# A change to a kernel

A Trainium2 kernel in raw Bass. Each change is traced through the code before it is run; then its result is given, and at the end why.

## The inputs

From the reference program:

~~~python
kernel_name = 'mk_dlrm_tower_d1_rec_r8_f6bb90'
~~~

The reference program's inputs, by name, type and shape:

~~~text
r_dense_output: float32 [2048, 128]
ids: int32 [2048, 26]
tbl_0: float32 [1000, 128]
tbl_1: float32 [12500, 128]
tbl_2: float32 [1000, 128]
tbl_3: float32 [125000, 128]
tbl_4: float32 [1250, 128]
tbl_5: float32 [1000, 128]
tbl_6: float32 [1000, 128]
tbl_7: float32 [12500, 128]
tbl_8: float32 [1000, 128]
tbl_9: float32 [1000, 128]
tbl_10: float32 [1250, 128]
tbl_11: float32 [12500, 128]
tbl_12: float32 [1000, 128]
tbl_13: float32 [12500, 128]
tbl_14: float32 [1000, 128]
tbl_15: float32 [1250, 128]
tbl_16: float32 [1000, 128]
tbl_17: float32 [1000, 128]
tbl_18: float32 [1250, 128]
tbl_19: float32 [1000, 128]
tbl_20: float32 [1000, 128]
tbl_21: float32 [1000, 128]
tbl_22: float32 [12500, 128]
tbl_23: float32 [1000, 128]
tbl_24: float32 [1250, 128]
tbl_25: float32 [1000, 128]
W_top1: float32 [607, 512]
b_top1: float32 [512]
W_top2: float32 [512, 256]
b_top2: float32 [256]
W_top3: float32 [256, 1]
~~~

## The kernel

This version passes the check below.

~~~python
import concourse.bass as bass
from concourse import mybir
from contextlib import ExitStack
TILE, TILES, QUADS = 128, 2, 4
ONE_HOT = 8
def dlrm_tower_kernel(nc, dense, ids, ids_hot, tables, tables_hot, w_top1, b_top1, w_top2, b_top2, w_top3, out):
    fp32 = mybir.dt.float32
    fp32r = mybir.dt.float32r
    i32 = mybir.dt.int32
    ALU = mybir.AluOpType
    ACT = mybir.ActivationFunctionType
    P = 128
    D = dense.shape[1]
    B = dense.shape[0]
    NX = len(tables_hot)
    NGV = len(tables) + 1
    F = NGV + NX
    J, Q = QUADS, 32
    N = P * TILES
    R = TILES * Q
    U = B // N
    GROUPS = [range(g, min(g + 4, NGV)) for g in range(0, NGV, 4)]
    NG = len(GROUPS)
    QB = 16
    NP = F * (F - 1) // 2
    ZC = 3
    ZP = NP // ZC
    OFF = [f * (F - 1) - f * (f - 1) // 2 for f in range(F)]
    H1, H2 = w_top1.shape[1], w_top2.shape[1]
    M1, M2 = H1 // P, H2 // P
    V = tables_hot[0].shape[0]
    VC = 8
    VP = V // VC
    T_STEPS = [(0, 1), (2, 3), (4,)]
    ORDER = [("V", 0), ("T", (0, 2)), ("O", 0), ("V", 1), ("O", 1), ("V", 2), ("G", (0, 0)), ("C", (0, 0)), ("Z", 0), ("O", 2),
             ("G", (0, 1)), ("C", (0, 1)), ("T", (1, 0)), ("L1", 0), ("T", (1, 1)), ("O", 3), ("T", (1, 2)), ("L1", 1),
             ("O", 4), ("D", 0), ("G", (1, 0)), ("C", (1, 0)), ("L2", 0), ("O", 5), ("L2", 1), ("T", (0, 0)), ("O", 6),
             ("T", (0, 1)), ("G", (1, 1)), ("C", (1, 1)), ("O", 7), ("L3", 0)]
    FIRST = [("O", 0), ("G", (0, 0)), ("C", (0, 0)), ("W", 0), ("G", (0, 1)), ("C", (0, 1)), ("T", (1, 0)), ("O", 1),
             ("W", 1), ("T", (1, 1)), ("O", 2), ("W", 2), ("T", (1, 2)), ("O", 3), ("G", (1, 0)), ("C", (1, 0)), ("O", 4),
             ("W", 3), ("G", (1, 1)), ("C", (1, 1)), ("O", 5), ("D", 0), ("T", (0, 0)), ("O", 6), ("T", (0, 1)), ("O", 7)]
    LAST = [("T", (0, 2)), ("V", 0), ("G", (0, 0)), ("V", 1), ("V", 2), ("C", (0, 0)), ("G", (0, 1)), ("Z", 0),
            ("C", (0, 1)), ("T", (1, 0)), ("L1", 0), ("L1", 1), ("T", (1, 1)), ("D", 0), ("T", (1, 2)), ("L2", 0),
            ("G", (1, 0)), ("C", (1, 0)), ("L2", 1), ("G", (1, 1)), ("C", (1, 1)), ("L3", 0)]
    T_FIRST = [2, 5, 7]
    assert NX % 2 == 0 and NX == 8 and TILES * NG % 2 == 0 and NP % ZC == 0 and V == VC * VP
    assert M1 == 4 and M2 == 2 and U * N == B and U > 3
    VB = 3
    VF = [range(f, min(f + 2 * VB, F - 1)) for f in range(0, F - 1, 2 * VB)]
    assert F % 2 == 1
    V_STEPS = [(0, 1), (2, 3), (4,)]
    Z0 = len(VF)
    Z_BATCHES = [(0, 1), (2,)]
    L10 = Z0 + 2
    L11, L20 = L10 + 1, L10 + 2
    L30 = L20 + 2
    NB = L30 + 1
    LAST_V = [range(0, 6), range(6, 12), range(12, 18), range(18, F - 1)]
    LAST_SHARE = [(0, 2), (1, 3)]
    assert NB % 2 == 0 and Z0 == 5
    LAST_Z_AFTER = [(1, 0), (1, 1), (2, 2)]
    assert OFF[LAST_V[1][0]] >= ZP and OFF[LAST_V[2][0]] >= 2 * ZP
    ctx = ExitStack()
    with ctx:
        def sb_(name, shape, dt=fp32):
            return ctx.enter_context(nc.sbuf_tensor(name, shape, dt))
        def sem(name):
            return ctx.enter_context(nc.semaphore(name))
        idx = [sb_(f"idx{s}", [P, NGV - 1], i32) for s in range(2)]
        emb = [sb_(f"emb{s}", [P, NGV, D]) for s in range(2)]
        embT = sb_("embT", [P, TILES, P * F + 32 - F])
        hotT = sb_("hotT", [P, NX, N])
        idx_hot = sb_("idx_hot", [P, NX, N], i32)
        row_i = sb_("row_i", [P, VC], i32)
        less_row = sb_("less_row", [P, 1])
        row = sb_("row", [P, VC])
        hot = [sb_(f"hot{s}", [VP, VC, N], fp32r) for s in range(2)]
        tab_hi = sb_("tab_hi", [VP, NX, VC, D], fp32r)
        tab_lo = sb_("tab_lo", [VP, NX, VC, D], fp32r)
        denseT = sb_("denseT", [P, J, R])
        dense_hi = sb_("dense_hi", [P, N], fp32r)
        dense_lo = sb_("dense_lo", [P, N], fp32r)
        gram = sb_("gram", [P, F, R])
        pairs = sb_("pairs", [R, J, NP])
        pairs_hi = sb_("pairs_hi", [ZP, ZC, N], fp32r)
        pairs_lo = sb_("pairs_lo", [ZP, ZC, N], fp32r)
        h1 = sb_("h1", [P, M1, N])
        h1_hi = sb_("h1_hi", [P, M1, N], fp32r)
        h1_lo = sb_("h1_lo", [P, M1, N], fp32r)
        h2 = sb_("h2", [P, M2, N])
        S0 = NGV - VC
        stage = [h1[:, :, :].rearrange("p m n -> p (m n)"), gram[:, :, :].rearrange("p f r -> p (f r)")[:, 0:M1 * N],
                 embT[:, 1, NX * N:NX * N + VC * D], emb[1][:, S0:NGV, :].rearrange("p f d -> p (f d)"),
                 h2[:, :, :].rearrange("p m n -> p (m n)")]
        assert VC * D <= M1 * N <= F * R and NX * N + VC * D <= P * F and H1 <= M2 * N
        first_hot = embT[:, 1, 0:NX * N].rearrange("p (x n) -> p x n", n=N)
        y = sb_("y", [P, U * TILES])
        wz_hi = sb_("wz_hi", [ZP, ZC, H1], fp32r)
        wz_lo = sb_("wz_lo", [ZP, ZC, H1], fp32r)
        wd = sb_("wd", [P, H1])
        wd_hi = sb_("wd_hi", [P, H1], fp32r)
        wd_lo = sb_("wd_lo", [P, H1], fp32r)
        w2_hi = sb_("w2_hi", [P, M1, H2], fp32r)
        w2_lo = sb_("w2_lo", [P, M1, H2], fp32r)
        w3 = sb_("w3", [P, M2])
        b1 = sb_("b1", [P, M1])
        b2 = sb_("b2", [P, M2])
        ident = sb_("ident", [P, P])
        def bank(name):
            return ctx.enter_context(nc.psum_tensor(name, [P, 512], fp32))
        tp = [bank(f"tp{i}") for i in range(2)]
        op = bank("op")
        ip = bank("ip")
        gp = [bank(f"gp{i}") for i in range(2)]
        wp = [bank(f"wp{i}") for i in range(2)]
        s_ident = sem("s_ident")
        s_zero = sem("s_zero")
        s_pad = sem("s_pad")
        s_rowi = sem("s_rowi")
        s_less_row = sem("s_less_row")
        s_row = sem("s_row")
        s_stage = [sem(f"s_stage{s}") for s in range(5)]
        s_hi = sem("s_hi")
        s_lo = sem("s_lo")
        s_wd = sem("s_wd")
        s_small = sem("s_small")
        s_idx = [sem(f"s_idx{s}") for s in range(2)]
        s_dense = [sem(f"s_dense{s}") for s in range(2)]
        s_emb = [[sem(f"s_emb{s}_{g}") for g in range(NG)] for s in range(2)]
        s_idx_hot = [sem(f"s_idx_hot{i}") for i in range(NX // 2)]
        first_float = sem("first_float")
        ip_full = sem("ip_full")
        hot_made = sem("hot_made")
        op_full = sem("op_full")
        op_free = sem("op_free")
        hot_moved = sem("hot_moved")
        tp_full = [sem(f"tp_full{b}") for b in range(2)]
        tp_free = [sem(f"tp_free{b}") for b in range(2)]
        gp_full = [sem(f"gp_full{b}") for b in range(2)]
        gp_free = [sem(f"gp_free{b}") for b in range(2)]
        wp_full = [sem(f"wp_full{b}") for b in range(2)]
        wp_free = [sem(f"wp_free{b}") for b in range(2)]
        dense_hi_done = sem("dense_hi_done")
        h1_half = sem("h1_half")
        dense_cut = sem("dense_cut")
        pairs_cut = sem("pairs_cut")
        h1_cut = sem("h1_cut")
        h1_done = sem("h1_done")
        s_out = sem("s_out")
        v_full = sem("v_full")
        v_act = sem("v_act")
        v_dve = sem("v_dve")
        z_full = sem("z_full")
        z_hi = sem("z_hi")
        z_lo = sem("z_lo")
        l1_full = sem("l1_full")
        l1_raw = sem("l1_raw")
        l1_hi = sem("l1_hi")
        l1_lo = sem("l1_lo")
        l2_full = sem("l2_full")
        h2_act = sem("h2_act")
        h2_dve = sem("h2_dve")
        l3_full = sem("l3_full")
        y_done = sem("y_done")
        TU = TILES * NG // 2
        GU = TILES
        WU = NB // 2
        def wait(eng, semaphore, value):
            if not isinstance(value, int) or value > 0:
                eng.wait_ge(semaphore, value)
        def units(eng, unit):
            unit(0)
            with eng.Fori(1, U - 2) as u:
                unit(u)
            unit(U - 2)
            unit(U - 1)
        def before(u, a):
            return not isinstance(u, int) or 0 <= u + a < U
        def steps(u):
            return FIRST if not before(u, -1) else ORDER if before(u, 1) else LAST
        STAGED = NX + 4
        def staged_in(k):
            if k < NX:
                return k % 4, 16 * (k // 4 + 1), k - 3
            return [(0, 16 * (NX // 4 + 1), NX - 3), (4, 16, 0), (0, 16 * (NX // 4 + 2), NX + 1), (4, 48, NX + 2)][k - NX]
        block = ctx.enter_context(nc.Block())
        @block.sync
        def _(sp):
            def load_tile(u, t):
                at = u * N + t * P
                sp.dma_start(idx[t][:, :], ids[bass.ds(at, P), :]).then_inc(s_idx[t], 16)
                sp.dma_start(emb[t][:, 0, :], dense[bass.ds(at, P), :]).then_inc(s_dense[t], 16)
            def load_idx_hot(v, i):
                sp.dma_start(idx_hot[:, 2 * i:2 * i + 2, :],
                             ids_hot[bass.ds(v, 1), 2 * i * N:2 * (i + 1) * N].to_broadcast([P, 2 * N])
                             .rearrange("p (x n) -> p x n", n=N)).then_inc(s_idx_hot[i], 16)
            def load_stage(k):
                s, _, cut_before = staged_in(k)
                wait(sp, s_lo, cut_before)
                if k < NX:
                    sp.dma_start(stage[s][0:VP, :], tables_hot[k].rearrange("(p c) d -> p (c d)", c=VC)).then_inc(s_stage[s], 16)
                elif k == NX:
                    sp.dma_start(stage[s][0:ZP, :], w_top1[D:D + 2 * ZP, :].rearrange("(c p) n -> p c n", p=ZP)
                                 ).then_inc(s_stage[s], 16)
                elif k == NX + 1:
                    sp.dma_start(stage[s][0:ZP, 0:H1], w_top1[D + 2 * ZP:D + NP, :]).then_inc(s_stage[s], 16)
                elif k == NX + 2:
                    sp.dma_start(stage[s][:, :], w_top2.rearrange("(k p) n -> p k n", p=P)).then_inc(s_stage[s], 16)
                else:
                    sp.dma_start(wd[:, :], w_top1[0:D, :]).then_inc(s_stage[s], 16)
                    sp.dma_start(stage[s][:, 0:H1], w_top1[D + NP:, :]).then_inc(s_stage[s], 16)
            load_tile(0, 0)
            load_idx_hot(0, 0)
            load_stage(0)
            load_stage(1)
            load_idx_hot(0, 1)
            load_stage(2)
            load_stage(3)
            for i in range(2, NX // 2):
                load_idx_hot(0, i)
            load_tile(0, 1)
            for k in range(4, NX):
                load_stage(k)
            for i in range(NX // 2):
                sp.wait_ge(first_float, i + 1)
                load_idx_hot(1, i)
            sp.dma_start(w3[:, :], w_top3).then_inc(s_small, 16)
            sp.dma_start(b1[:, :], b_top1).then_inc(s_small, 16)
            sp.dma_start(b2[:, :], b_top2).then_inc(s_small, 16)
            load_stage(NX)
            load_stage(NX + 1)
            def unit(u):
                if before(u, 1):
                    for t in range(TILES):
                        n = (t + 1) * NG - 1
                        sp.wait_ge(tp_full[n % 2], u * TU + n // 2 + 1)
                        load_tile(u + 1, t)
                        if not before(u, -1) and t == 0:
                            load_stage(NX + 2)
                            load_stage(NX + 3)
                        if before(u, 2):
                            for i in (2 * t, 2 * t + 1):
                                sp.wait_ge(ip_full, u * NX // 2 + i + 1)
                                load_idx_hot(u + 2, i)
            units(sp, unit)
        @block.gpsimd
        def _(pool):
            nc.gpsimd.memset(ident[:, :], 0.0).then_inc(s_zero, 1)
            nc.gpsimd.iota(row_i[:, :], [[1, VC]], base=0, channel_multiplier=VC).then_inc(s_rowi, 1)
            nc.gpsimd.memset(embT[:, :, P * F:], 0.0).then_inc(s_pad, 1)
            pool.wait_ge(s_zero, 1)
            nc.gpsimd.affine_select(out=ident[:, :], in_=ident[:, :], compare_op=ALU.not_equal, fill=1.0,
                                    base=0, pattern=[[-1, P]], channel_multiplier=1).then_inc(s_ident, 1)
            pool.wait_ge(s_rowi, 1)
            nc.gpsimd.tensor_copy(row[:, :], row_i[:, :]).then_inc(s_row, 1)
            turned = [pool.alloc_register(f"turned{b}") for b in range(2)]
            for b in range(2):
                pool.reg_mov(turned[b], 1)
            def unit(u):
                for t in range(TILES):
                    pool.wait_ge(s_idx[t], u * 16 + 16)
                    for g, vectors in enumerate(GROUPS):
                        b = (t * NG + g) % 2
                        if isinstance(u, int):
                            wait(pool, tp_full[b], (u - 1) * TU + (t * NG + g) // 2 + 1 if u else 0)
                        else:
                            pool.wait_ge(tp_full[b], turned[b])
                            pool.reg_add(turned[b], turned[b], 1)
                        if not before(u, -1) and t == 1 and S0 in vectors:
                            pool.wait_ge(s_lo, NX)
                        for f in vectors:
                            if f:
                                nc.gpsimd.indirect_dma_start(
                                    emb[t][:, f, :], None, tables[f - 1],
                                    bass.IndirectOffsetOnAxis(ap=idx[t][:, f - 1:f], axis=0),
                                ).then_inc(s_emb[t][g], 16)
            units(pool, unit)
        def part(k):
            s = stage[staged_in(k)[0]]
            if k < NX:
                return s[0:VP, :], tab_hi[:, k, :, :], tab_lo[:, k, :, :]
            if k == NX:
                return s[0:ZP, :], wz_hi[:, 0:2, :], wz_lo[:, 0:2, :]
            if k == NX + 1:
                return s[0:ZP, 0:H1], wz_hi[:, 2, :], wz_lo[:, 2, :]
            if k == NX + 2:
                return s[:, :], w2_hi[:, :, :], w2_lo[:, :, :]
            return wd[:, :], wd_hi[:, :], wd_lo[:, :]
        def flat(ap):
            return ap if len(ap.shape) == 2 else ap.rearrange("p a b -> p (a b)")
        def embT_of(f, n, t):
            return embT[:, t, 0:P * F].rearrange("p (b f) -> p f b", f=F)[:, f:f + n, :]
        def o_bank(v, k):
            return wp[0] if isinstance(v, int) and v == 0 and k % 2 else op
        V_BANKS, Z_BANKS = [tp[0], tp[1], op, ip], [wp[0], tp[0], tp[1]]
        L1_BANKS, L2_BANKS, L3_BANK = [gp[0], gp[1], wp[1], op], [wp[0], ip], tp[0]
        def copy_pairs(copy, src, vectors):
            for i, f in enumerate(vectors):
                lot = slice(i % 2 * R, i % 2 * R + R)
                last = copy(pairs[:, :, OFF[f]:OFF[f] + F - 1 - f],
                            src[lot, i // 2 * P:(i // 2 + 1) * P].rearrange("p (j f) -> p j f", f=32)[:, :, f + 1:F])
            return last
        @block.vector
        def _(dve):
            def make_hot(v, k):
                n = v * NX + k
                wait(dve, op_full, n - 1)
                if isinstance(v, int) and v == 0:
                    dve.wait_ge(first_float, k // 2 + 1)
                    for c in range(VC):
                        last = nc.vector.tensor_scalar(hot[k % 2][:, c, :], first_hot[0:VP, k, :], float(c),
                                                       None, ALU.is_equal)
                    last.then_inc(hot_made, 1)
                    return
                if k % 2 == 0:
                    dve.wait_ge(ip_full, (v - 1) * NX // 2 + k // 2 + 1)
                indices = ip[0:VP, k % 2 * N:(k % 2 + 1) * N]
                nc.vector.tensor_tensor(hot[k % 2][:, :, :], indices.unsqueeze(1).broadcast_to([VP, VC, N]),
                                        row[0:VP, :].unsqueeze(2).broadcast_to([VP, VC, N]),
                                        ALU.is_equal).then_inc(hot_made, 1)
            def cut(k):
                src, hi, lo = part(k)
                if k == STAGED - 1:
                    place, come, _ = staged_in(k)
                    dve.wait_ge(s_stage[place], come)
                    nc.vector.tensor_tensor(wd[:, :], wd[:, :], stage[place][:, 0:H1], ALU.add).then_inc(s_wd, 1)
                dve.wait_ge(s_hi, k + 1)
                nc.vector.tensor_tensor(flat(lo), flat(src), flat(hi).bitcast(fp32), ALU.subtract).then_inc(s_lo, 1)
            dve.wait_ge(s_row, 1)
            make_hot(0, 0)
            cut(0)
            make_hot(0, 1)
            cut(1)
            for k in range(2, NX):
                cut(k)
                make_hot(0, k)
            make_hot(1, 0)
            def unit(u):
                dve.wait_ge(op_free, (u + 1) * NX)
                if before(u, -1):
                    dve.wait_ge(gp_full[1], u * GU)
                for t in range(TILES):
                    nc.vector.tensor_copy(embT_of(NGV, NX, t), hotT[:, :, t * P:(t + 1) * P]).then_inc(hot_moved, 1)
                if not before(u, -1):
                    make_hot(1, 1)
                for step, a in steps(u):
                    if step == "D":
                        if before(u, -1):
                            dve.wait_ge(wp_full[L11 % 2], (u - 1) * WU + L11 // 2 + 1)
                        cut_dense(u)
                    elif step == "O" and before(u, 1):
                        if a + 2 < NX:
                            make_hot(u + 1, a + 2)
                        elif before(u, 2):
                            make_hot(u + 2, a + 2 - NX)
                    elif before(u, -1):
                        tower(u - 1, step, a)
                    elif step == "W":
                        cut(NX + a)
            def cut_dense(u):
                dve.wait_ge(tp_free[NG % 2], u * TU + NG // 2 + 1)
                src = denseT[:, :, :].rearrange("p j r -> p (j r)")
                nc.vector.tensor_copy(dense_hi[:, :], src).then_inc(dense_hi_done, 1)
                dve.wait_ge(dense_hi_done, u + 1)
                nc.vector.tensor_tensor(dense_lo[:, :], src, dense_hi[:, :].bitcast(fp32), ALU.subtract).then_inc(dense_cut, 1)
            def tower(u, step, a):
                if step == "Z":
                    for i, chunks in enumerate(Z_BATCHES):
                        b = (Z0 + i) % 2
                        cs = slice(chunks[0], chunks[-1] + 1)
                        dve.wait_ge(pairs_cut, u * 2 + i + 1)
                        nc.vector.tensor_tensor(flat(pairs_lo[:, cs, :]), wp[b][0:ZP, 0:len(chunks) * N],
                                                flat(pairs_hi[:, cs, :]).bitcast(fp32),
                                                ALU.subtract).then_inc(wp_free[b], 1)
                elif step == "L1":
                    dve.wait_ge(h1_cut, u * 2 + a + 1)
                    half = slice(2 * a, 2 * a + 2)
                    nc.vector.tensor_tensor(flat(h1_lo[:, half, :]), flat(h1[:, half, :]),
                                            flat(h1_hi[:, half, :]).bitcast(fp32), ALU.subtract).then_inc(h1_done, 1)
            def last_tower():
                for i in LAST_SHARE[1]:
                    dve.wait_ge(v_full, i + 1)
                    copy_pairs(nc.vector.tensor_copy, V_BANKS[i], LAST_V[i]).then_inc(v_dve, 1)
                for c in range(ZC):
                    dve.wait_ge(z_hi, c + 1)
                    nc.vector.tensor_tensor(pairs_lo[:, c, :], Z_BANKS[c][0:ZP, 0:N], pairs_hi[:, c, :].bitcast(fp32),
                                            ALU.subtract).then_inc(z_lo, 1)
                for m in range(M1):
                    dve.wait_ge(l1_raw, m + 1)
                    nc.vector.tensor_copy(h1_hi[:, m, :], h1[:, m, :]).then_inc(l1_hi, 1)
                    dve.wait_ge(l1_hi, m + 1)
                    nc.vector.tensor_tensor(h1_lo[:, m, :], h1[:, m, :], h1_hi[:, m, :].bitcast(fp32),
                                            ALU.subtract).then_inc(l1_lo, 1)
                dve.wait_ge(l2_full, 2)
                nc.vector.tensor_scalar(h2[:, 1, :], L2_BANKS[1][:, 0:N], b2[:, 1:2], 0.0, ALU.add, ALU.max).then_inc(h2_dve, 1)
            units(dve, unit)
            last_tower()
        @block.scalar
        def _(act):
            def copy(dst, src):
                return nc.scalar.activation(dst, src, ACT.Copy)
            def indices(v, k):
                n = v * NX + k
                if not (isinstance(v, int) and n == NX):
                    act.wait_ge(hot_made, n)
                act.wait_ge(s_idx_hot[k // 2], v * 16 + 16)
                copy(ip[0:VP, :], flat(idx_hot[0:VP, k:k + 2, :])).then_inc(ip_full, 1)
            def cut(k):
                src, hi, _ = part(k)
                if k < STAGED - 1:
                    place, come, _ = staged_in(k)
                    act.wait_ge(s_stage[place], come)
                else:
                    act.wait_ge(s_wd, 1)
                copy(flat(hi), src).then_inc(s_hi, 1)
            def looked_up(v, k):
                n = v * NX + k
                act.wait_ge(op_full, n + 1)
                copy(hotT[:, k, :], o_bank(v, k)[:, 0:N]).then_inc(op_free, 1)
            def turned(u, t, part):
                for g in T_STEPS[part]:
                    vectors = GROUPS[g]
                    n = t * NG + g
                    b = n % 2
                    act.wait_ge(tp_full[b], u * TU + n // 2 + 1)
                    if g == 0:
                        if t == 0:
                            wait(act, dense_cut, u)
                        copy(denseT[:, :, t * Q:(t + 1) * Q],
                             tp[b][:, 0:P].rearrange("p (j q) -> p j q", q=Q))
                    copy(embT_of(vectors[0], len(vectors), t),
                         tp[b][:, 0:len(vectors) * P].rearrange("p (f b) -> p f b", b=P)
                         ).then_inc(tp_free[b], 1)
            def first_indices(i):
                act.wait_ge(s_idx_hot[i], 16)
                nc.scalar.activation(first_hot[0:VP, 2 * i:2 * i + 2, :], idx_hot[0:VP, 2 * i:2 * i + 2, :], ACT.Identity,
                                     bias=less_row[0:VP, :]).then_inc(first_float, 1)
            act.wait_ge(s_rowi, 1)
            nc.scalar.activation(less_row[:, :], row_i[:, 0:1], ACT.Identity, scale=-1.0).then_inc(s_less_row, 1)
            act.wait_ge(s_less_row, 1)
            first_indices(0)
            for k in range(NX + 2):
                if k < NX:
                    cut(k)
                if k % 2 == 0 and k + 2 < NX:
                    first_indices(k // 2 + 1)
                if k >= 2:
                    looked_up(0, k - 2)
                    if k - 2 in T_FIRST:
                        turned(0, 0, T_FIRST.index(k - 2))
                if k == NX - 2:
                    indices(1, 0)
            act.wait_ge(s_small, 48)
            def unit(u):
                for step, a in steps(u):
                    if step == "O" and a == 0:
                        act.wait_ge(hot_moved, (u + 1) * TILES)
                    if step == "T":
                        t, part = a
                        if t == 1 or part == 2:
                            turned(u, t, part)
                        elif before(u, 1):
                            turned(u + 1, t, part)
                    elif step == "C":
                        t, b = a
                        act.wait_ge(gp_full[b], u * GU + t + 1)
                        at = t * Q + b * QB
                        copy(gram[:, :, at:at + QB].rearrange("p f r -> p r f"),
                             gp[b][:, 0:QB * F].rearrange("p (q f) -> p q f", f=F)).then_inc(gp_free[b], 1)
                    elif step == "O":
                        if before(u, 1):
                            looked_up(u + 1, a)
                            if a % 2 == 0:
                                if a + 2 < NX:
                                    indices(u + 1, a + 2)
                                elif before(u, 2):
                                    indices(u + 2, 0)
                    elif before(u, -1):
                        tower(u - 1, step, a)
                    elif step == "W":
                        cut(NX + a)
            def tower(u, step, a):
                if step == "V":
                    for i in V_STEPS[a]:
                        b = i % 2
                        act.wait_ge(wp_full[b], u * WU + i // 2 + 1)
                        copy_pairs(copy, wp[b], VF[i]).then_inc(wp_free[b], 1)
                elif step == "Z":
                    for i, chunks in enumerate(Z_BATCHES):
                        n = Z0 + i
                        act.wait_ge(wp_full[n % 2], u * WU + n // 2 + 1)
                        copy(flat(pairs_hi[:, chunks[0]:chunks[-1] + 1, :]),
                             wp[n % 2][0:ZP, 0:len(chunks) * N]).then_inc(pairs_cut, 1)
                elif step == "L1":
                    n = L10 + a
                    act.wait_ge(wp_full[n % 2], u * WU + n // 2 + 1)
                    for i in range(2):
                        m = 2 * a + i
                        last = nc.scalar.activation(h1[:, m, :], wp[n % 2][:, i * N:(i + 1) * N], ACT.Relu, bias=b1[:, m:m + 1])
                        last.then_inc([h1_half, wp_free[n % 2]][i], 1)
                    act.wait_ge(h1_half, u * 2 + a + 1)
                    act.wait_ge(wp_free[n % 2], u * WU + n // 2 + 1)
                    half = slice(2 * a, 2 * a + 2)
                    copy(flat(h1_hi[:, half, :]), flat(h1[:, half, :])).then_inc(h1_cut, 1)
                elif step == "L2":
                    n = L20 + a
                    act.wait_ge(wp_full[n % 2], u * WU + n // 2 + 1)
                    nc.scalar.activation(h2[:, a, :], wp[n % 2][:, 0:N], ACT.Relu, bias=b2[:, a:a + 1]).then_inc(wp_free[n % 2], 1)
                elif step == "L3":
                    n = L30
                    act.wait_ge(wp_full[n % 2], u * WU + n // 2 + 1)
                    copy(y[:, bass.ds(u * TILES, TILES)], wp[n % 2][:, 0:TILES]).then_inc(wp_free[n % 2], 1)
            def last_tower():
                for i in LAST_SHARE[0]:
                    act.wait_ge(v_full, i + 1)
                    copy_pairs(copy, V_BANKS[i], LAST_V[i]).then_inc(v_act, 1)
                for c in range(ZC):
                    act.wait_ge(z_full, c + 1)
                    copy(pairs_hi[:, c, :], Z_BANKS[c][0:ZP, 0:N]).then_inc(z_hi, 1)
                for m in range(M1):
                    act.wait_ge(l1_full, m + 1)
                    nc.scalar.activation(h1[:, m, :], L1_BANKS[m][:, 0:N], ACT.Relu,
                                         bias=b1[:, m:m + 1]).then_inc(l1_raw, 1)
                act.wait_ge(l2_full, 1)
                nc.scalar.activation(h2[:, 0, :], L2_BANKS[0][:, 0:N], ACT.Relu, bias=b2[:, 0:1]).then_inc(h2_act, 1)
                act.wait_ge(l3_full, 1)
                copy(y[:, (U - 1) * TILES:U * TILES], L3_BANK[:, 0:TILES]).then_inc(y_done, 1)
                act.wait_ge(y_done, 1)
                act.wait_ge(wp_free[L30 % 2], (U - 1) * WU)
                act.dma_start(out, y[:, :]).then_inc(s_out, 16)
            act.wait_ge(s_lo, NX)
            units(act, unit)
            last_tower()
            act.wait_ge(s_out, 16)
        @block.tensor
        def _(pe):
            def look_up(v, k):
                n = v * NX + k
                pe.wait_ge(hot_made, n + 1)
                first = isinstance(v, int) and v == 0
                wait(pe, op_free, n - 1 if first else n)
                if first:
                    pe.wait_ge(s_lo, k + 1)
                for c in range(VC):
                    for part_of in (tab_hi, tab_lo):
                        last = nc.tensor.matmul(o_bank(v, k)[:, 0:N], part_of[:, k, c, :], hot[k % 2][:, c, :],
                                                start=(c == 0 and part_of is tab_hi),
                                                stop=(c == VC - 1 and part_of is tab_lo))
                last.then_inc(op_full, 1)
            def products(o, terms):
                all_ = [m for w_hi, w_lo, x_hi, x_lo in terms for m in ((w_hi, x_hi), (w_hi, x_lo), (w_lo, x_hi))]
                for i, (w, x) in enumerate(all_):
                    last = nc.tensor.matmul(o, w, x, start=(i == 0), stop=(i == len(all_) - 1))
                return last
            def turn(u, t, part):
                for g in T_STEPS[part]:
                    vectors = GROUPS[g]
                    n = t * NG + g
                    b = n % 2
                    if g == 0:
                        pe.wait_ge(s_dense[t], u * 16 + 16)
                    rows = 16 * len([f for f in vectors if f])
                    pe.wait_ge(s_emb[t][g], u * rows + rows)
                    wait(pe, tp_free[b], u * TU + n // 2)
                    for i, f in enumerate(vectors):
                        last = nc.tensor.transpose(tp[b][:, i * P:(i + 1) * P], emb[t][:, f, :], ident[:, :])
                    last.then_inc(tp_full[b], 1)
            pe.wait_ge(s_ident, 1)
            pe.wait_ge(s_pad, 1)
            for k in range(NX):
                look_up(0, k)
                if k in T_FIRST:
                    turn(0, 0, T_FIRST.index(k))
            def unit(u):
                for step, a in steps(u):
                    if step == "T":
                        t, part = a
                        if t == 1 or part == 2:
                            turn(u, t, part)
                        elif before(u, 1):
                            turn(u + 1, t, part)
                    elif step == "G":
                        t, b = a
                        if b == 0:
                            for i in range(2):
                                pe.wait_ge(tp_free[i], u * TU + ((t + 1) * NG + 1 - i) // 2)
                            pe.wait_ge(hot_moved, u * TILES + t + 1)
                        wait(pe, gp_free[b], u * GU + t)
                        for q in range(QB):
                            for j in range(J):
                                at = (j * Q + b * QB + q) * F
                                last = nc.tensor.matmul(gp[b][32 * j:32 * j + 32, q * F:(q + 1) * F],
                                                        embT[:, t, at:at + 32], embT[:, t, at:at + F],
                                                        start=True, stop=True)
                        last.then_inc(gp_full[b], 1)
                    elif step == "O":
                        if before(u, 1):
                            look_up(u + 1, a)
                    elif before(u, -1):
                        tower(u - 1, step, a)
            turned = pe.alloc_register("turned")
            pe.reg_mov(turned, (Z0 + 1) // 2)
            def tower(u, step, a):
                if step == "V":
                    if a == 0:
                        for b in range(2):
                            pe.wait_ge(gp_free[b], (u + 1) * GU)
                    for i in V_STEPS[a]:
                        b = i % 2
                        wait(pe, wp_free[b], u * WU + i // 2)
                        for k, f in enumerate(VF[i][::2]):
                            last = nc.tensor.transpose(wp[b][:, k * P:(k + 1) * P],
                                                       gram[:, f:f + 2, :].rearrange("p f r -> p (f r)"), ident[:, :])
                        last.then_inc(wp_full[b], 1)
                elif step == "Z":
                    pe.wait_ge(wp_free[1], u * WU + Z0 // 2)
                    if isinstance(u, int):
                        pe.wait_ge(wp_free[0], u * WU + (Z0 + 1) // 2)
                    else:
                        pe.wait_ge(wp_free[0], turned)
                        pe.reg_add(turned, turned, WU)
                    for i, chunks in enumerate(Z_BATCHES):
                        b = (Z0 + i) % 2
                        for k, c in enumerate(chunks):
                            for j in range(J):
                                last = nc.tensor.transpose(wp[b][0:ZP, k * N + j * R:k * N + (j + 1) * R],
                                                           pairs[:, j, c * ZP:(c + 1) * ZP], ident[0:R, 0:R])
                        last.then_inc(wp_full[b], 1)
                elif step == "L1":
                    n = L10 + a
                    if a == 0:
                        pe.wait_ge(s_lo, STAGED)
                        for b in range(2):
                            pe.wait_ge(wp_free[b], u * WU + (L10 + 1 - b) // 2)
                        pe.wait_ge(dense_cut, u + 1)
                    wait(pe, wp_free[n % 2], u * WU + n // 2)
                    for i in range(2):
                        cols = slice((2 * a + i) * P, (2 * a + i + 1) * P)
                        last = products(wp[n % 2][:, i * N:(i + 1) * N],
                                        [(wd_hi[:, cols], wd_lo[:, cols], dense_hi[:, :], dense_lo[:, :])]
                                        + [(wz_hi[:, c, cols], wz_lo[:, c, cols], pairs_hi[:, c, :], pairs_lo[:, c, :])
                                           for c in range(ZC)])
                    last.then_inc(wp_full[n % 2], 1)
                elif step == "L2":
                    n = L20 + a
                    pe.wait_ge(h1_done, u * 2 + 2)
                    wait(pe, wp_free[n % 2], u * WU + n // 2)
                    cols = slice(a * P, (a + 1) * P)
                    products(wp[n % 2][:, 0:N], [(w2_hi[:, k, cols], w2_lo[:, k, cols], h1_hi[:, k, :], h1_lo[:, k, :])
                                                 for k in range(M1)]).then_inc(wp_full[n % 2], 1)
                elif step == "L3":
                    n = L30
                    for b in range(2):
                        pe.wait_ge(wp_free[b], u * WU + (L30 + 1 - b) // 2)
                    for i in range(TILES):
                        for k in range(M2):
                            last = nc.tensor.matmul(wp[n % 2][:, i:i + 1], h2[:, k, i * P:(i + 1) * P], w3[:, k:k + 1],
                                                    start=(k == 0), stop=(k == M2 - 1))
                    last.then_inc(wp_full[n % 2], 1)
            def last_tower():
                def layer_1(m, w_hi, w_lo, x_hi, x_lo, first=False, final=False):
                    cols = slice(m * P, (m + 1) * P)
                    o = L1_BANKS[m][:, 0:N]
                    nc.tensor.matmul(o, w_hi[:, cols], x_hi, start=first, stop=False)
                    nc.tensor.matmul(o, w_hi[:, cols], x_lo, start=False, stop=False)
                    return nc.tensor.matmul(o, w_lo[:, cols], x_hi, start=False, stop=final)
                def layer_1_dense(m):
                    layer_1(m, wd_hi, wd_lo, dense_hi[:, :], dense_lo[:, :], first=True)
                pe.wait_ge(dense_cut, U)
                for b in range(2):
                    pe.wait_ge(wp_free[b], (U - 1) * WU)
                pe.wait_ge(gp_free[0], U * GU)
                layer_1_dense(0)
                layer_1_dense(2)
                pe.wait_ge(gp_free[1], U * GU)
                for i, vectors in enumerate(LAST_V):
                    for k, f in enumerate(vectors[::2]):
                        last = nc.tensor.transpose(V_BANKS[i][:, k * P:(k + 1) * P],
                                                   gram[:, f:f + 2, :].rearrange("p f r -> p (f r)"), ident[:, :])
                    last.then_inc(v_full, 1)
                layer_1_dense(1)
                for c in range(ZC):
                    by_act, by_dve = LAST_Z_AFTER[c]
                    wait(pe, v_act, by_act)
                    wait(pe, v_dve, by_dve)
                    for j in range(J):
                        last = nc.tensor.transpose(Z_BANKS[c][0:ZP, j * R:(j + 1) * R],
                                                   pairs[:, j, c * ZP:(c + 1) * ZP], ident[0:R, 0:R])
                    last.then_inc(z_full, 1)
                layer_1_dense(3)
                for c in range(ZC):
                    pe.wait_ge(z_lo, c + 1)
                    for m in range(M1):
                        last = layer_1(m, wz_hi[:, c, :], wz_lo[:, c, :], pairs_hi[:, c, :], pairs_lo[:, c, :],
                                       final=c == ZC - 1)
                        if c == ZC - 1:
                            last.then_inc(l1_full, 1)
                for k in range(M1):
                    pe.wait_ge(l1_lo, k + 1)
                    for a in range(M2):
                        cols = slice(a * P, (a + 1) * P)
                        nc.tensor.matmul(L2_BANKS[a][:, 0:N], w2_hi[:, k, cols], h1_hi[:, k, :], start=(k == 0), stop=False)
                        nc.tensor.matmul(L2_BANKS[a][:, 0:N], w2_hi[:, k, cols], h1_lo[:, k, :], start=False, stop=False)
                        last = nc.tensor.matmul(L2_BANKS[a][:, 0:N], w2_lo[:, k, cols], h1_hi[:, k, :], start=False,
                                                stop=(k == M1 - 1))
                        if k == M1 - 1:
                            last.then_inc(l2_full, 1)
                pe.wait_ge(h2_act, 1)
                pe.wait_ge(h2_dve, 1)
                for i in range(TILES):
                    for k in range(M2):
                        last = nc.tensor.matmul(L3_BANK[:, i:i + 1], h2[:, k, i * P:(i + 1) * P], w3[:, k:k + 1],
                                                start=(k == 0), stop=(k == M2 - 1))
                last.then_inc(l3_full, 1)
            units(pe, unit)
            last_tower()
def in_tiles(a):
    q = TILE // QUADS
    a = a.reshape(a.shape[0] // (TILE * TILES), QUADS, TILES, q, a.shape[1])
    return a.transpose(0, 2, 1, 3, 4).reshape(-1, a.shape[4])
def kernel(**inputs):
    import numpy as np
    import concourse.bacc as bacc
    from concourse.bass_utils import run_bass_kernel_spmd
    nc = bacc.Bacc("TRN2", target_bir_lowering=False, num_devices=1)
    arrays = {}
    def feed(name, a):
        a = np.ascontiguousarray(a)
        arrays[f"in_{name}"] = a
        return nc.dram_tensor(f"in_{name}", a.shape, mybir.dt.from_np(a.dtype), kind="ExternalInput").ap()
    n_tables = inputs["ids"].shape[1]
    by_size = sorted(range(n_tables), key=lambda i: inputs[f"tbl_{i}"].shape[0])
    one_hot = sorted(by_size[:ONE_HOT])
    gathered = [i for i in range(n_tables) if i not in one_hot]
    order = [0] + [i + 1 for i in gathered + one_hot]
    n_vectors, width = n_tables + 1, inputs["r_dense_output"].shape[1]
    row_of, row = {}, width
    for f in range(n_vectors):
        for g in range(f + 1, n_vectors):
            row_of[f, g] = row
            row += 1
    pair_rows = [row_of[min(order[a], order[b]), max(order[a], order[b])]
                 for a in range(n_vectors) for b in range(a + 1, n_vectors)]
    w_top1 = np.asarray(inputs["W_top1"])
    w_top1 = w_top1[list(range(width)) + pair_rows + list(range(row, w_top1.shape[0]))]
    ids_rows = in_tiles(np.asarray(inputs["ids"]))
    unit = TILE * TILES
    ids_hot = ids_rows[:, one_hot].reshape(-1, unit, ONE_HOT).transpose(0, 2, 1).reshape(-1, ONE_HOT * unit)
    by_partition = [np.asarray(inputs[n]).reshape(-1, TILE).T for n in ("b_top1", "b_top2", "W_top3")]
    dense = feed("dense", in_tiles(np.asarray(inputs["r_dense_output"])))
    ids = feed("ids", ids_rows[:, gathered])
    hot = feed("ids_hot", ids_hot)
    tables = [feed(f"tbl_{i}", np.asarray(inputs[f"tbl_{i}"])) for i in gathered]
    tables_hot = [feed(f"tbl_{i}", np.asarray(inputs[f"tbl_{i}"])) for i in one_hot]
    w1 = feed("W_top1", w_top1)
    w2 = feed("W_top2", np.asarray(inputs["W_top2"]))
    b1, b2, w3 = (feed(n, a) for n, a in zip(("b_top1", "b_top2", "W_top3"), by_partition))
    out = nc.dram_tensor("out_y", (TILE, dense.shape[0] // TILE), mybir.dt.float32, kind="ExternalOutput").ap()
    dlrm_tower_kernel(nc, dense, ids, hot, tables, tables_hot, w1, b1, w2, b2, w3, out)
    r = run_bass_kernel_spmd(nc, [arrays], core_ids=[0])
    return np.ascontiguousarray(r.results[0]["out_y"].T).reshape(-1, 1)
~~~

## The check

Each version is built for the chip and then run in the instruction-level simulator with its race detector on. The run must end, and the outputs must be finite and agree with the reference within bounds. A version can fail by a data race, a semaphore race, a deadlock, NaN or inf, wrong values, a read of memory that it has not written, or a refusal by the build. The simulator fills memory that was never written with NaN and refuses most reads of bytes that still belong to an earlier tile.

## Change 1, to the kernel above

~~~diff
--- before.py
+++ after.py
@@ -22,6 +22,7 @@
     GROUPS = [range(g, min(g + 4, NGV)) for g in range(0, NGV, 4)]
     NG = len(GROUPS)
     QB = 16
+    QG = 4
     NP = F * (F - 1) // 2
     ZC = 3
     ZP = NP // ZC
@@ -39,8 +40,8 @@
     FIRST = [("O", 0), ("G", (0, 0)), ("C", (0, 0)), ("W", 0), ("G", (0, 1)), ("C", (0, 1)), ("T", (1, 0)), ("O", 1),
              ("W", 1), ("T", (1, 1)), ("O", 2), ("W", 2), ("T", (1, 2)), ("O", 3), ("G", (1, 0)), ("C", (1, 0)), ("O", 4),
              ("W", 3), ("G", (1, 1)), ("C", (1, 1)), ("O", 5), ("D", 0), ("T", (0, 0)), ("O", 6), ("T", (0, 1)), ("O", 7)]
-    LAST = [("T", (0, 2)), ("V", 0), ("G", (0, 0)), ("V", 1), ("V", 2), ("C", (0, 0)), ("G", (0, 1)), ("Z", 0),
-            ("C", (0, 1)), ("T", (1, 0)), ("L1", 0), ("L1", 1), ("T", (1, 1)), ("D", 0), ("T", (1, 2)), ("L2", 0),
+    LAST = [("T", (0, 2)), ("V", 0), ("G", (0, 0)), ("C", (0, 0)), ("V", 1), ("V", 2), ("G", (0, 1)), ("C", (0, 1)),
+            ("Z", 0), ("T", (1, 0)), ("L1", 0), ("L1", 1), ("T", (1, 1)), ("D", 0), ("T", (1, 2)), ("L2", 0),
             ("G", (1, 0)), ("C", (1, 0)), ("L2", 1), ("G", (1, 1)), ("C", (1, 1)), ("L3", 0)]
     T_FIRST = [2, 5, 7]
     assert NX % 2 == 0 and NX == 8 and TILES * NG % 2 == 0 and NP % ZC == 0 and V == VC * VP
@@ -68,7 +69,7 @@
             return ctx.enter_context(nc.semaphore(name))
         idx = [sb_(f"idx{s}", [P, NGV - 1], i32) for s in range(2)]
         emb = [sb_(f"emb{s}", [P, NGV, D]) for s in range(2)]
-        embT = sb_("embT", [P, TILES, P * F + 32 - F])
+        embT = sb_("embT", [P, TILES, P * 32])
         hotT = sb_("hotT", [P, NX, N])
         idx_hot = sb_("idx_hot", [P, NX, N], i32)
         row_i = sb_("row_i", [P, VC], i32)
@@ -92,12 +93,12 @@
         stage = [h1[:, :, :].rearrange("p m n -> p (m n)"), gram[:, :, :].rearrange("p f r -> p (f r)")[:, 0:M1 * N],
                  embT[:, 1, NX * N:NX * N + VC * D], emb[1][:, S0:NGV, :].rearrange("p f d -> p (f d)"),
                  h2[:, :, :].rearrange("p m n -> p (m n)")]
-        assert VC * D <= M1 * N <= F * R and NX * N + VC * D <= P * F and H1 <= M2 * N
+        assert VC * D <= M1 * N <= F * R and NX * N + VC * D <= P * 32 and H1 <= M2 * N
         first_hot = embT[:, 1, 0:NX * N].rearrange("p (x n) -> p x n", n=N)
         y = sb_("y", [P, U * TILES])
         wz_hi = sb_("wz_hi", [ZP, ZC, H1], fp32r)
         wz_lo = sb_("wz_lo", [ZP, ZC, H1], fp32r)
-        wd = sb_("wd", [P, H1])
+        wd = h1[:, 0:2, :].rearrange("p m n -> p (m n)")
         wd_hi = sb_("wd_hi", [P, H1], fp32r)
         wd_lo = sb_("wd_lo", [P, H1], fp32r)
         w2_hi = sb_("w2_hi", [P, M1, H2], fp32r)
@@ -115,7 +116,6 @@
         wp = [bank(f"wp{i}") for i in range(2)]
         s_ident = sem("s_ident")
         s_zero = sem("s_zero")
-        s_pad = sem("s_pad")
         s_rowi = sem("s_rowi")
         s_less_row = sem("s_less_row")
         s_row = sem("s_row")
@@ -163,7 +163,8 @@
         l3_full = sem("l3_full")
         y_done = sem("y_done")
         TU = TILES * NG // 2
-        GU = TILES
+        GS = QB // QG
+        GU = TILES * 2 * GS // 2
         WU = NB // 2
         def wait(eng, semaphore, value):
             if not isinstance(value, int) or value > 0:
@@ -207,6 +208,7 @@
                 elif k == NX + 2:
                     sp.dma_start(stage[s][:, :], w_top2.rearrange("(k p) n -> p k n", p=P)).then_inc(s_stage[s], 16)
                 else:
+                    sp.wait_ge(s_lo, NX + 3)
                     sp.dma_start(wd[:, :], w_top1[0:D, :]).then_inc(s_stage[s], 16)
                     sp.dma_start(stage[s][:, 0:H1], w_top1[D + NP:, :]).then_inc(s_stage[s], 16)
             load_tile(0, 0)
@@ -247,7 +249,6 @@
         def _(pool):
             nc.gpsimd.memset(ident[:, :], 0.0).then_inc(s_zero, 1)
             nc.gpsimd.iota(row_i[:, :], [[1, VC]], base=0, channel_multiplier=VC).then_inc(s_rowi, 1)
-            nc.gpsimd.memset(embT[:, :, P * F:], 0.0).then_inc(s_pad, 1)
             pool.wait_ge(s_zero, 1)
             nc.gpsimd.affine_select(out=ident[:, :], in_=ident[:, :], compare_op=ALU.not_equal, fill=1.0,
                                     base=0, pattern=[[-1, P]], channel_multiplier=1).then_inc(s_ident, 1)
@@ -289,7 +290,7 @@
         def flat(ap):
             return ap if len(ap.shape) == 2 else ap.rearrange("p a b -> p (a b)")
         def embT_of(f, n, t):
-            return embT[:, t, 0:P * F].rearrange("p (b f) -> p f b", f=F)[:, f:f + n, :]
+            return embT[:, t, :].rearrange("p (q j f) -> p f j q", j=J, f=32)[:, f:f + n, :, :]
         def o_bank(v, k):
             return wp[0] if isinstance(v, int) and v == 0 and k % 2 else op
         V_BANKS, Z_BANKS = [tp[0], tp[1], op, ip], [wp[0], tp[0], tp[1]]
@@ -299,6 +300,13 @@
                 lot = slice(i % 2 * R, i % 2 * R + R)
                 last = copy(pairs[:, :, OFF[f]:OFF[f] + F - 1 - f],
                             src[lot, i // 2 * P:(i // 2 + 1) * P].rearrange("p (j f) -> p j f", f=32)[:, :, f + 1:F])
+            return last
+        def copy_gram(copy, t, b, s, quads):
+            at = t * Q + b * QB + s * QG
+            for j in quads:
+                lot = slice(32 * j, 32 * j + 32)
+                last = copy(gram[lot, :, at:at + QG].rearrange("p f r -> p r f"),
+                            gp[s % 2][lot, 0:QG * J * F].rearrange("p (k j f) -> p k j f", j=J, f=F)[:, :, j, :])
             return last
         @block.vector
         def _(dve):
@@ -339,12 +347,21 @@
                 dve.wait_ge(op_free, (u + 1) * NX)
                 if before(u, -1):
                     dve.wait_ge(gp_full[1], u * GU)
+                else:
+                    for t in range(TILES):
+                        nc.vector.memset(embT[:, t, :].rearrange("p (b f) -> p b f", f=32)[:, :, F:], 0.0)
                 for t in range(TILES):
-                    nc.vector.tensor_copy(embT_of(NGV, NX, t), hotT[:, :, t * P:(t + 1) * P]).then_inc(hot_moved, 1)
+                    nc.vector.tensor_copy(embT_of(NGV, NX, t), hotT[:, :, t * P:(t + 1) * P].rearrange("p x (j q) -> p x j q", j=J)
+                                          ).then_inc(hot_moved, 1)
                 if not before(u, -1):
                     make_hot(1, 1)
                 for step, a in steps(u):
-                    if step == "D":
+                    if step == "C":
+                        t, b = a
+                        for s in range(GS):
+                            dve.wait_ge(gp_full[s % 2], u * GU + (t * 2 + b) * GS // 2 + s // 2 + 1)
+                            copy_gram(nc.vector.tensor_copy, t, b, s, (2, 3)).then_inc(gp_free[s % 2], 1)
+                    elif step == "D":
                         if before(u, -1):
                             dve.wait_ge(wp_full[L11 % 2], (u - 1) * WU + L11 // 2 + 1)
                         cut_dense(u)
@@ -429,7 +446,7 @@
                         copy(denseT[:, :, t * Q:(t + 1) * Q],
                              tp[b][:, 0:P].rearrange("p (j q) -> p j q", q=Q))
                     copy(embT_of(vectors[0], len(vectors), t),
-                         tp[b][:, 0:len(vectors) * P].rearrange("p (f b) -> p f b", b=P)
+                         tp[b][:, 0:len(vectors) * P].rearrange("p (f j q) -> p f j q", j=J, q=Q)
                          ).then_inc(tp_free[b], 1)
             def first_indices(i):
                 act.wait_ge(s_idx_hot[i], 16)
@@ -463,10 +480,9 @@
                             turned(u + 1, t, part)
                     elif step == "C":
                         t, b = a
-                        act.wait_ge(gp_full[b], u * GU + t + 1)
-                        at = t * Q + b * QB
-                        copy(gram[:, :, at:at + QB].rearrange("p f r -> p r f"),
-                             gp[b][:, 0:QB * F].rearrange("p (q f) -> p q f", f=F)).then_inc(gp_free[b], 1)
+                        for s in range(GS):
+                            act.wait_ge(gp_full[s % 2], u * GU + (t * 2 + b) * GS // 2 + s // 2 + 1)
+                            copy_gram(copy, t, b, s, (0, 1)).then_inc(gp_free[s % 2], 1)
                     elif step == "O":
                         if before(u, 1):
                             looked_up(u + 1, a)
@@ -566,7 +582,6 @@
                         last = nc.tensor.transpose(tp[b][:, i * P:(i + 1) * P], emb[t][:, f, :], ident[:, :])
                     last.then_inc(tp_full[b], 1)
             pe.wait_ge(s_ident, 1)
-            pe.wait_ge(s_pad, 1)
             for k in range(NX):
                 look_up(0, k)
                 if k in T_FIRST:
@@ -585,14 +600,16 @@
                             for i in range(2):
                                 pe.wait_ge(tp_free[i], u * TU + ((t + 1) * NG + 1 - i) // 2)
                             pe.wait_ge(hot_moved, u * TILES + t + 1)
-                        wait(pe, gp_free[b], u * GU + t)
-                        for q in range(QB):
-                            for j in range(J):
-                                at = (j * Q + b * QB + q) * F
-                                last = nc.tensor.matmul(gp[b][32 * j:32 * j + 32, q * F:(q + 1) * F],
-                                                        embT[:, t, at:at + 32], embT[:, t, at:at + F],
+                        for s in range(GS):
+                            n = (t * 2 + b) * GS // 2 + s // 2
+                            wait(pe, gp_free[s % 2], 2 * (u * GU + n))
+                            for k in range(QG):
+                                q = b * QB + s * QG + k
+                                four = embT[:, t, q * J * 32:(q + 1) * J * 32]
+                                last = nc.tensor.matmul(gp[s % 2][:, k * J * F:(k + 1) * J * F],
+                                                        four, four.rearrange("p (j f) -> p j f", f=32)[:, :, 0:F],
                                                         start=True, stop=True)
-                        last.then_inc(gp_full[b], 1)
+                            last.then_inc(gp_full[s % 2], 1)
                     elif step == "O":
                         if before(u, 1):
                             look_up(u + 1, a)
@@ -604,7 +621,7 @@
                 if step == "V":
                     if a == 0:
                         for b in range(2):
-                            pe.wait_ge(gp_free[b], (u + 1) * GU)
+                            pe.wait_ge(gp_free[b], (u + 1) * 2 * GU)
                     for i in V_STEPS[a]:
                         b = i % 2
                         wait(pe, wp_free[b], u * WU + i // 2)
@@ -669,10 +686,10 @@
                 pe.wait_ge(dense_cut, U)
                 for b in range(2):
                     pe.wait_ge(wp_free[b], (U - 1) * WU)
-                pe.wait_ge(gp_free[0], U * GU)
+                pe.wait_ge(gp_free[0], U * 2 * GU)
                 layer_1_dense(0)
                 layer_1_dense(2)
-                pe.wait_ge(gp_free[1], U * GU)
+                pe.wait_ge(gp_free[1], U * 2 * GU)
                 for i, vectors in enumerate(LAST_V):
                     for k, f in enumerate(vectors[::2]):
                         last = nc.tensor.transpose(V_BANKS[i][:, k * P:(k + 1) * P],
~~~

### Trace

1. The hunks in order.
   - `QG = 4` is new.
   - `LAST` is reordered: `("C", (0, 0))` moves ahead of `("V", 1)` and `("V", 2)`, and `("C", (0, 1))` moves ahead of `("Z", 0)`.
   - `embT` grows to `P * 32` per tile, with a matching assert.
   - `wd` becomes a view of `h1[:, 0:2, :]`.
   - `s_pad` and its memset go.
   - `GS = 4`, `GU = 8`.
   - SP waits for `s_lo` at `NX + 3` before loading `wd`.
   - `embT_of` is laid out (q, j, f) with f padded to 32.
   - `copy_gram` is new and evacuates by quadrant.
   - DVE zeroes the pads in unit 0, permutes the hot copy, and gains a "C" step for quadrants 2 and 3. ACT keeps quadrants 0 and 1.
   - PE's "G" becomes 4 subgroups of 4 matmuls, alternating `gp[0]` and `gp[1]`.
   - Waits on `gp_free` double.

2. Shapes. The asserts and five groups fit F = 27, NGV = 19, N = 256, R = 64, ZP = 117. A "G" matmul takes `four`, 128 columns, against 4×27 = 108 columns. Four of them fill 432 fp32 columns, inside a 512-column bank. Every matmul starts and stops alone, so has_written bits matter little. `copy_gram` takes partitions 32j to 32j+31 and column block j, which is the diagonal block wanted. Partitions 27 to 31 of a quadrant come from pad columns.

3. Are the pads written before PE reads them? DVE runs `memset(embT[:, t, :]...[:, :, F:], 0.0)` for both tiles, then the hot copies with `hot_moved`. PE waits `hot_moved, u * TILES + t + 1`. The Trainium skill's PSUM page calls the VectorE queue strict FIFO. `embT[:, 1]` earlier held `stage[2]` and `first_hot`; DVE waits `op_free` at 8, which follows each look-up, each of which waited for `s_lo` and `hot_made`. The staged readers have finished. Later copies write only f below 27, so the pads survive. Closed.

4. Does `wd` on `h1` clash? `stage[0]` is `h1`, used by cut NX+2 for `w_top2`. The line `sp.wait_ge(s_lo, NX + 3)` means that cut's lo half is done, and the hi half came before it. The next writer of `h1` is "L1" on ACT in unit 1, after `wp_full`, for which PE waited `s_lo, STAGED`. Can SP's wait stall the rest? It is met by "W" 2 in `FIRST`, which needs hot indices for unit 1 and tile (0, 1), both loaded in the prologue. No cycle. `s_stage[4]` still totals 48.

5. Space. Per partition in bytes: embT 32768, tab_hi and tab_lo 65536, emb 19456, hot 16384, hotT and idx_hot 16384, h1 family 12288, wz pair 12288, w2 pair 8192, gram 6912, pairs 5616, pairs_hi/lo 6144, wd_hi/lo 4096, dense buffers 3072, h2 2048, ident 512, idx 144. That is 211840, plus about 100 and `y` at 8 bytes a unit. The usable 208 KiB is about 212,800, so at U = 8 it fits.

6. `gp_free` counts. Each parity is filled 8 times a unit and freed by two increments each time, 16 a unit. PE waits `2 * (u * GU + n)`, with n = 0, 0, 1, 1 over s = 0..3 in the first block and 6, 6, 7, 7 in the last. Could one engine alone meet it? Neither can increment for fill m+1 before PE fills it, so 2m needs both engines. `gp_full` waits run 1, 1, 2, 2 in the first block and 8 at the end of the unit. The counts agree, and the wait `gp_full[1], u * GU` for reuse of the hot columns is the last s = 3.

7. Who reads `gram` while it is refilled? It is one buffer. "V" of `tower(u - 1)` on PE transposes `gram[:, f:f + 2, :]` over all 64 r; "C" of unit u writes `gram[lot, :, at:at + QG]` over all f.
   In `ORDER`, "V" 0, 1 and 2 all precede `("G", (0, 0))` on PE. "C" waits for `gp_full` of that group, and matmuls complete in program order, so the reads are finished. Middle units are sound. `FIRST` has no "V".

8. Now `LAST`, u = U−1: `("T", (0, 2)), ("V", 0), ("G", (0, 0)), ("C", (0, 0)), ("V", 1), ("V", 2)`.
   PE: "V" 0 transposes vectors 0 to 11 of unit U−2's gram. Then "G" runs s = 0, 1, waits for `gp_free` of each before s = 2, 3, and increments `gp_full`. Then "V" 1 transposes vectors 12 to 23, and "V" 2 the rest.
   ACT and DVE: "C" (0, 0) for s = 0 waits only on `gp_full[0]` and writes r 0 to 3 of every f. Subgroup s = 1 writes r 4 to 7. Both finish before PE can pass s = 2, thus before "V" 1 reads: unit U−2's rows there are already replaced.

9. Is anything ordering s = 2 and 3 against "V" 1? PE's only wait at i = 2 is `wait(pe, wp_free[b], u * WU + i // 2)`, met by ACT's "V" 0 copy, which ACT issues before its "C". At i = 3 it is the same for bank 1. No wait on `gp_free` stands between "G" (0, 0) and "V" 1: that wait is `if a == 0` only. So after the s = 2 and 3 matmuls, ACT and DVE write r 8 to 15 of gram while PE transposes all r of vectors 12 to 23. For DVE's quadrants not even ACT's queue order enters. The old list kept "C" behind ACT's "V" 1 and 2, whose `wp_full` waits closed this.

10. Remaining places. In `last_tower`, gram is read after `gp_free` reaches `U * 2 * GU` on both banks, complete. Concurrent ACT and DVE reads of one gp bank use quadrants 0, 1 against 2, 3; the Trainium skill's PSUM page says different quadrants of a bank run clean.

11. Weighing: the refill of `gram` in `LAST` before "V" 1 and 2 have read it is reached on every schedule. It gives both wrong pair values (s = 0, 1) and unordered accesses to the same SBUF bytes (s = 2, 3). The detector should report the unordered write and read during the run, before any output is compared. The forecast is a data race on `gram` in the last unit.

Verdict before the run: it fails with a data race (chance of passing: 4 in 100).

### Result

The version failed with a data race.

~~~text
RaceCondition: Single-core race (core 0)
WRITE(gram) without proper synchronization with prior op READ(gram) which is PE instruction #2386, but this WRITE is only synchronized with PE instructions through #2381.
Prior Instruction I-3401 :  PE Matmult wait:S[wp_free0]>=37 out=[dt.float32@wp0_set:[[512, 128], [1, 128]]] in=[dt.float32@ident_set:[[128, 128], [1, 128]], dt.float32@gram_set+768:[[1728, 128], [1, 128]]] start_tensor_calc=True stop_tensor_calc=True is_transpose=True tile_size=(128, 128) tile_position=(0, 0) 
Current Instruction I-1135 : DVE TensorCopy wait:S[gp_full0]>=58 out=[dt.float32@gram_set+110600:[[1728, 32], [1, 4], [64, 27]]] in=[dt.float32@gp0_set+32822:[[512, 32], [108, 4], [1, 27]]] 
~~~

## Trying a fix

Step 9 found this. PE #2386 at `wp_free0` >= 37 is "V" 1, i = 2, at f = 12 (`gram` +768). DVE's `gp_full0` >= 58 is s = 2, quadrant 2, r = 8 (+110600). "V" 1 and 2 must precede `("G", (0, 0))`.

~~~diff
--- before.py
+++ after.py
@@ -41,5 +41,5 @@
              ("W", 1), ("T", (1, 1)), ("O", 2), ("W", 2), ("T", (1, 2)), ("O", 3), ("G", (1, 0)), ("C", (1, 0)), ("O", 4),
              ("W", 3), ("G", (1, 1)), ("C", (1, 1)), ("O", 5), ("D", 0), ("T", (0, 0)), ("O", 6), ("T", (0, 1)), ("O", 7)]
-    LAST = [("T", (0, 2)), ("V", 0), ("G", (0, 0)), ("C", (0, 0)), ("V", 1), ("V", 2), ("G", (0, 1)), ("C", (0, 1)),
+    LAST = [("T", (0, 2)), ("V", 0), ("V", 1), ("V", 2), ("G", (0, 0)), ("C", (0, 0)), ("G", (0, 1)), ("C", (0, 1)),
             ("Z", 0), ("T", (1, 0)), ("L1", 0), ("L1", 1), ("T", (1, 1)), ("D", 0), ("T", (1, 2)), ("L2", 0),
             ("G", (1, 0)), ("C", (1, 0)), ("L2", 1), ("G", (1, 1)), ("C", (1, 1)), ("L3", 0)]
~~~

Every "C" write then waits for a `gp_full` that follows all of PE's "V" transposes, as in `ORDER`. PE, ACT and DVE walk the same list, so no count changes. Moving only "C" behind "V" 2 would deadlock: s = 2 needs `gp_free` from "C". "Z" still follows all "V" copies. The remaining risk is a hidden fault in the rest of the last unit, in `last_tower` or in the output values; recounting those waits finds none. Chance of passing: 92 in 100.

The patched version passed the check.

The run confirms that the reordered `LAST` clears the race and ends with values in bounds; the patched version was not run on a chip. The patch cures the fault. PE no longer has the s = 0 and 1 matmuls of "G" (0, 0) to issue while ACT's "V" 0 copies free the `wp` banks for "V" 1. The s = 2 and 3 matmuls had to wait in any case for "C" copies that ACT issues after those of "V" 0. `ORDER` already puts every "V" before "G" (0, 0) and `FIRST` has no "V", so no other list needs mending.

## Why change 1 failed

The deciding rule, that a refill of `gram` needs a wait covering its readers, comes from the code and the message. The passing kernel also issued "G" (0, 0) before "V" 1, but held "C" behind ACT's "V" 1 and 2, whose `wp_full` waits covered the reads. A chip is harmed too: by the code's own waits, s = 0 and 1 overwrite r 0 to 7 before "V" 1 reads them.

The trace in hindsight. The forecast was right, by the true cause, and step 9 decided it.

Step 8 says that "V" 2 transposes "the rest", but `VF[4]` holds only vectors 24 and 25, and vector 26 is never transposed; nothing turns on this. Step 8 has another false clause: "Both finish before PE can pass s = 2". PE's s = 2 waits only on `gp_free[0]`, so only the s = 0 copies must be done. The s = 1 copies gate s = 3 through `gp_free[1]`. Both still precede "V" 1, so the conclusion stands.

The doubts closed in steps 3, 4, 5 and 6 met no objection in the simulator: the patched version keeps the pads, the `wd` view, the space and the counts, and passes. The overwritten values of s = 0 and 1 were not run to an output comparison.

To carry over. When a step list shared by several engines moves the evacuation into a single buffer, check in each list, the last unit's included, that every read of the old contents is issued on PE before the matmuls whose semaphore releases the refill, or is covered by another wait.
